# A change to a kernel

A Trainium2 kernel in raw Bass. Each change is traced through the code before it is run; then its result is given, and at the end why.

## The inputs

From the reference program:

~~~python
kernel_name = 'mk_lm_tower_d2_tok_ids1024_r4_63945b'
~~~

The reference program's inputs, by name, type and shape:

~~~text
x: int32 [16, 128]
L0_tok_domain_map: int32 [50257]
L0_tok_emb_table: float32 [50257, 256]
L0_tok_W_exp: float32 [8, 32, 256]
L0_tok_W_proj: float32 [8, 256, 32]
L0_attn_W_dq: float32 [128, 256]
L0_attn_W_uq: float32 [256, 128]
L0_attn_W_dkv: float32 [128, 256]
L0_attn_W_uk: float32 [256, 128]
L0_attn_W_uv: float32 [256, 128]
L0_attn_W_o: float32 [256, 256]
L0_ffn_gate_w: float32 [256, 8]
L0_ffn_gate_b: float32 [8]
L0_ffn_expert_w: float32 [8, 256, 256]
L0_ffn_expert_b: float32 [8, 256]
L1_attn_conv_w: float32 [256, 4]
L1_attn_in_w: float32 [64, 256]
L1_attn_in_b: float32 [64]
L1_attn_dt_w: float32 [16, 256]
L1_attn_dt_b: float32 [16]
L1_attn_tr_w: float32 [64, 16]
L1_attn_out_w: float32 [256, 64]
L1_attn_out_b: float32 [256]
L1_ffn_w_gate: float32 [704, 256]
L1_ffn_w_up: float32 [704, 256]
L1_ffn_w_down: float32 [256, 704]
~~~

## The kernel

This version passes the check below. Parts that the changes do not touch are left out, as marked.

~~~python
import concourse.bass as bass
from concourse import mybir
from contextlib import ExitStack
F32 = mybir.dt.float32
BF16 = mybir.dt.bfloat16
I32 = mybir.dt.int32
ALU = mybir.AluOpType
ACT = mybir.ActivationFunctionType
AX = mybir.AxisListType
SEQS = 16
T = 128
D = 256
KD = D // 128
DOMAINS = 8
EXPAND = 32
LATENT = 128
HEADS = 16
HS = D // HEADS
GROUP = 32
QUARTERS = 4
HPQ = HEADS // QUARTERS
EXPERTS = 8
EPQ = EXPERTS // QUARTERS
STATE = 64
RANK = 16
TAPS = 4
INNER = 704
KI = 6
BLOCK = 16
LN_EPS = 1e-5
THRESHOLD = 0.1
MASKED = -1e30
PAIRS = SEQS // 2
EXPONENT_BITS = 0x7F800000
HALF_BIT = 0x00400000
MAGIC = float(2 ** 22)
LEAST_SIZE = (1.0 + 2.0 ** -7) * 2 ** 22
GU_TILES = 2 * INNER // 128
WEIGHT_PIECES = 6
WEIGHT_STEPS = 10
GU_JOBS = (GU_TILES + 1) // 2
# ... lines 42 to 47 stand in the diff
          dt_b, tr_wT, out_wT, out_b, w_gate, w_up, w_down, out):
    ctx = ExitStack()
    with ctx:
        def sb(name, shape, dt=F32):
            return ctx.enter_context(nc.sbuf_tensor(name, shape, dt))
        def sem(name):
            return ctx.enter_context(nc.semaphore(name))
        def sems(name, count):
            return [sem(f"{name}{k}") for k in range(count)]
        hidden = sb("hidden", [T, SEQS, D])
        ids_sb = sb("ids_sb", [T, SEQS], I32)
        dom_i = sb("dom_i", [T, SEQS], I32)
        dom_f = sb("dom_f", [T, SEQS])
        dom_no = sb("dom_no", [T, DOMAINS])
        routed = sb("routed", [T, SEQS, DOMAINS])
        ident = sb("ident", [128, 128])
        ident_bf = sb("ident_bf", [128, 128], BF16)
        causal_bf = sb("causal_bf", [128, HPQ, 128], BF16)
        minus_half = sb("minus_half", [128, 1])
        ln_eps_col = sb("ln_eps_col", [128, 1])
        ones_row = sb("ones_row", [1, 128])
        wexp_sb = sb("wexp_sb", [128, KD, D])
        wproj_sb = sb("wproj_sb", [128, KD, D])
        wdq_sb = sb("wdq_sb", [128, KD, LATENT])
        wdkv_sb = sb("wdkv_sb", [128, KD, LATENT])
        keff_sb = sb("keff_sb", [LATENT, D])
        head_rows = sb("head_rows", [128, 8])
        of_parity = sb("of_parity", [128, 2])
        veff_sb = sb("veff_sb", [LATENT, D])
        uk_prod = sb("uk_prod", [LATENT, LATENT])
        gatew_sb = sb("gatew_sb", [128, KD, EXPERTS])
        gateb_sb = sb("gateb_sb", [1, EXPERTS])
        expw_sb = sb("expw_sb", [128, KD, EXPERTS, D])
        expb_sb = sb("expb_sb", [EXPERTS, D])
        convw_sb = sb("convw_sb", [128, KD, TAPS])
# ... lines 83 to 125 left out
        g_w = sb("g_w", [T, 2, EXPERTS])
        wT = sb("wT", [EXPERTS, 2, T])
        acc = sb("acc", [T, 2, D])
        acc2 = sb("acc2", [T, 2, D])
        n3_tok = sb("n3_tok", [T, 2, D])
        n3T = sb("n3T", [128, 2, KD, TAPS - 1 + T])
        dt_act = sb("dt_act", [STATE + RANK, 2, T])
        stats = sb("stats", [T, 4, 2, 6])
        meanvar = sb("meanvar", [T, 4, 2, 2])
        rstd = sb("rstd", [T, 4, 2, 1])
        proj_all = sb("proj_all", [STATE, T, SEQS])
        drive = sb("drive", [STATE, T, SEQS])
        gated_all = probs[0:STATE, 1].rearrange("p h q -> p (h q)").rearrange("p (t s) -> p t s", s=SEQS)
        u_now = sb("u_now", [STATE, SEQS])
        stT = sb("stT", [STATE + 1, 2, T])
        by_time = expw_sb[:].rearrange("p k e n -> p (k e) n")
        xa, xq, xqT = n2_tok, n3_tok, n2T
        xsize = probsT[:, 1].bitcast(BF16).rearrange("p h q -> p (h q)")[:, 0:2 * D].rearrange("p (u n) -> p u n", u=2)
        xsc = sb("xsc", [T, 2, 3, D // BLOCK])
        sil, hm = (wgu_tmp[:].rearrange("p k n -> p (k n)")[:, c * 2 * INNER:(c + 1) * 2 * INNER]
                   .rearrange("p (u n) -> p u n", u=2) for c in (0, 1))
        hsize = sb("hsize", [T, 2, INNER], BF16)
        hq = sb("hq", [T, 2, INNER])
        hqT = probsT[:].rearrange("p u h q -> p (u h) q")[:, 0:2 * KI, :].rearrange("p (u k) q -> p u k q", u=2)
        hsc = sb("hsc", [T, 2, 3, INNER // BLOCK])
        res = sb("res", [T, 2, D])
        psum = ctx.enter_context(nc.psum_tensor("psum", [128, 8, 512], F32))
        pq = psum[:, 0:4, :]
        pback = [psum[:, 4 + u, :] for u in (0, 1)]
        pfront = [psum[:, 6 + u, :] for u in (0, 1)]
        pgu = [psum[:, 3 * u:3 * u + 3, :].rearrange("p b n -> p (b n)") for u in (0, 1)]
        poutp, pxT = psum[:, 6, 0:D], psum[:, 6, D:2 * D]
        pdown = psum[:, 7, 0:D]
        ids_loaded = sem("ids_loaded")
        a_weights, a_rest = sem("a_weights"), sem("a_rest")
# ... lines 161 to 167 stand in the diff
        prep_pe = sem("prep_pe")
        prep_copied = sem("prep_copied")
        wt_pe = sem("wt_pe")
        wt_copied = sem("wt_copied")
        base_copied = sem("base_copied")
        baseT_done, xT_ready = sem("baseT_done"), sem("xT_ready")
        expand_done, masked = sem("expand_done"), sem("masked")
        maskT_done, eT_ready = sem("maskT_done"), sem("eT_ready")
        proj_done, h1_done = sem("proj_done"), sem("h1_done")
        ln_stats, ln_aggr = sems("ln_stats", 4), sems("ln_aggr", 4)
        ln_eps, ln_rstd, ln_norm = sems("ln_eps", 4), sems("ln_rstd", 4), sems("ln_norm", 4)
        xnT_done, nT_ready = sem("xnT_done"), sem("nT_ready")
        lat_done, lat_ready = sem("lat_done"), sem("lat_ready")
        q_done, q_ready = sem("q_done"), sem("q_ready")
        k_done, k_ready = sem("k_done"), sem("k_ready")
        v_done, v_ready = sem("v_done"), sem("v_ready")
        s_done, s_max, p_ready = sems("s_done", 4), sems("s_max", 4), sems("p_ready", 4)
        pt_done, pt_ready = sems("pt_done", 4), sems("pt_ready", 4)
        yT_ready, yT_back = sem("yT_ready"), sem("yT_back")
        y_done, y_rsum, y_scaled, h2_done = sem("y_done"), sem("y_rsum"), sem("y_scaled"), sem("h2_done")
        xn2T_done, n2T_ready = sem("xn2T_done"), sem("n2T_ready")
        gate_done, gate_max, gate_exp = sem("gate_done"), sem("gate_max"), sem("gate_exp")
        gate_step = sems("gate_step", 5)
        w_ready = sem("w_ready")
        wT_done, wT_ready, bias_done = sem("wT_done"), sem("wT_ready"), sem("bias_done")
        moe_done, moe_read = sems("moe_done", 4), sems("moe_read", 4)
        mix_step = sems("mix_step", 2)
        h3_done = sem("h3_done")
        xn3T_done, n3T_ready = sem("xn3T_done"), sem("n3T_ready")
        in_done, p_stored, dt_ready = sem("in_done"), sem("p_stored"), sem("dt_ready")
        delta_done, d_stored = sem("delta_done"), sem("d_stored")
        silu_done, u_ready = sem("silu_done"), sem("u_ready")
        w_step = sem("w_step")
        st_ready, outp_done, h4_done = sem("st_ready"), sem("outp_done"), sem("h4_done")
        qx = sems("qx", 9)
        xqT_done, xqT_ready = sem("xqT_done"), sem("xqT_ready")
        gu_done, sil_gate, hm_ready = sem("gu_done"), sem("sil_gate"), sem("hm_ready")
        qh = sems("qh", 9)
        hqT_done, hqT_ready = sems("hqT_done", 2), sems("hqT_ready", 2)
# ... lines 207 to 209 left out
        def wait(eng, s, value):
            if isinstance(value, int) and value <= 0:
                return
            eng.wait_ge(s, value)
# ... lines 214 to 221 left out
        def count(eng, i, u, ahead=0):
            return 2 * i + u + ahead + 1 if isinstance(i, int) else eng.snap(2 * i + (u + ahead + 1))
        AHEAD = 40
        def steps_beside(j):
            return range(min(T, AHEAD + STEPS * j), min(T, AHEAD + STEPS * (j + 1)))
# ... lines 227 to 244 left out
            (wdqr_sb[:], w_dq_rows),
            (wuq_sb[:], w_uq.rearrange("(k p) n -> p k n", p=128)),
            (wuk_sb[:], w_uk.rearrange("(k p) n -> p k n", p=128)),
            (wuv_sb[:], w_uv.rearrange("(k p) n -> p k n", p=128)),
            (woT_sb[:], w_oT.rearrange("(k p) n -> p k n", p=128)),
            (gatew_sb[:], gate_w.rearrange("(k p) n -> p k n", p=128)),
            (gateb_sb[:], gate_b),
            (expb_sb[:], expert_b),
            (convw_sb[:], conv_w.rearrange("(k p) n -> p k n", p=128)),
            (inw_sb[:], in_wT.rearrange("(k p) n -> p k n", p=128)),
            (intap[:, TAPS - 1, :, STATE:], dt_wT.rearrange("(k p) n -> p k n", p=128)),
            (inb_sb[:], in_b),
            (dtb_sb[STATE:, :], dt_b),
            (trw_sb[STATE:, :], tr_wT),
            (outw_sb[0:STATE, :], out_wT),
            (outw_sb[STATE:, :], out_b),
        ] + [(expw_sb[:, :, e, :], expert_w[e].rearrange("(k p) n -> p k n", p=128))
             for e in range(EXPERTS)]
        ATTENTION_LOADS = 10
        half = INNER // 128 * 128
        b_loads = [
            (wgu_raw[:, 0:half // 128, :], w_gate[0:half, :].rearrange("(k p) n -> p k n", p=128)),
            (wgu_raw[0:64, half // 128, :], w_gate[half:INNER, :]),
            (wgu_raw[64:128, half // 128, :], w_up[0:64, :]),
            (wgu_raw[:, half // 128 + 1:, :], w_up[64:INNER, :].rearrange("(k p) n -> p k n", p=128)),
            (wd_raw, w_down.rearrange("(k p) n -> p k n", p=128)),
        ]
        @block.sync
        def _(sp):
            sp.dma_start(ids_sb[:], ids).then_inc(ids_loaded, 16)
            for dst, src in a_loads[:ATTENTION_LOADS]:
                sp.dma_start(dst, src).then_inc(a_weights, 16)
            for dst, src in a_loads[ATTENTION_LOADS:]:
                sp.dma_start(dst, src).then_inc(a_rest, 16)
            for dst, src in b_loads:
# ... lines 280 to 286 stand in the diff
                             res[:, j % 2, :]).then_inc(stored[j % 2], 16)
            for u in (0, 1):
                sp.wait_ge(stored[u], 16 * (TILES // 2))
        @block.gpsimd
        def _(pool):
            def gather(pair):
                for b in (2 * pair, 2 * pair + 1):
                    for dst, table in ((hidden[:, b, :], emb_table), (dom_i[:, b:b + 1], domain_map)):
                        pool.indirect_dma_start(
                            out=dst, out_offset=None, in_=table,
                            in_offset=bass.IndirectOffsetOnAxis(ap=ids_sb[:, b:b + 1], axis=0)
                        ).then_inc(gathered[min(pair, 2)], 16)
            pool.wait_ge(ids_loaded, 16)
            gather(0)
            pool.memset(ident[:], 1.0).then_inc(pool_set, 1)
            pool.memset(ident_bf[:], 1.0).then_inc(pool_set, 1)
            pool.memset(causal_bf[:], 0.0).then_inc(pool_set, 1)
            pool.memset(minus_half[:], -0.5).then_inc(pool_set, 1)
            pool.memset(ln_eps_col[:], LN_EPS).then_inc(pool_set, 1)
            for d in range(DOMAINS):
                pool.memset(dom_no[:, d:d + 1], float(d)).then_inc(pool_set, 1)
            pool.wait_ge(pool_set, CONSTANTS)
            pool.affine_select(out=ident[:], in_=ident[:], compare_op=ALU.is_equal, fill=0.0, base=0,
                               pattern=[[-1, 128]], channel_multiplier=1).then_inc(pool_set, 1)
            pool.affine_select(out=ident_bf[:], in_=ident_bf[:], compare_op=ALU.is_equal, fill=0.0,
                               base=0, pattern=[[-1, 128]], channel_multiplier=1).then_inc(pool_set, 1)
            pool.affine_select(out=causal_bf[:], in_=causal_bf[:], compare_op=ALU.is_ge, fill=MASKED,
                               base=0, pattern=[[0, HPQ], [-1, 128]], channel_multiplier=1).then_inc(pool_set, 1)
            def rstd_of(k, u, n):
                pool.wait_ge(ln_aggr[k], n)
                pool.tensor_tensor(rstd[:, k, u, :], meanvar[:, k, u, 1:2], ln_eps_col[:],
                                   ALU.add).then_inc(ln_eps[k], 1)
                pool.wait_ge(ln_eps[k], n)
                pool.tensor_tensor(rstd[:, k, u, :], rstd[:, k, u, :], minus_half[:],
                                   ALU.pow).then_inc(ln_rstd[k], 1)
            def body(i, front, back):
# ... lines 323 to 325 left out
                if front:
                    if isinstance(i, int):
                        pool.wait_ge(gathered[i + 1], 64)
                    for u in (0, 1):
                        wait(pool, baseT_done, fbefore)
                        pool.tensor_copy(x_tok[:, u, :], seq(hidden, i + 1, u)).then_inc(base_copied, 1)
# ... lines 332 to 341 left out
                    rstd_of(1, 0, n[0])
                if first:
                    gather(4)
                if back:
                    rstd_of(1, 1, n[1])
                    if first:
                        gather(5)
                    rstd_of(2, 0, n[0])
                    if first:
                        gather(6)
                    rstd_of(2, 1, n[1])
                if first:
                    gather(7)
                    pool.wait_ge(gathered[2], 64 * (PAIRS - 2))
            over_pairs(pool, body)
            def states(j):
                pool.wait_ge(silu_done, STEPS * (j + 1))
                wait(pool, outp_done, j - 1)
                g, p = (x[:, STEPS * j:STEPS * (j + 1), :].rearrange("p t s -> p (t s)") for x in (gated_all, proj_all))
                pool.tensor_tensor(stT[0:STATE, j % 2, :], g, p, ALU.add).then_inc(st_ready, 1)
            def rescale(values, scales, dst, given, n):
                v3, d3 = (x.rearrange("p (b e) -> p b e", e=BLOCK) for x in (values, dst))
                pool.tensor_tensor(d3, v3, scales.unsqueeze(2).to_broadcast(list(v3.shape)),
                                   ALU.mult).then_inc(given, 1)
            def x_rescaled(j):
                u = j % 2
                pool.wait_ge(qx[7], j + 1)
                wait(pool, xqT_done, j - 1)
                rescale(xa[:, u, :], xsc[:, u, 1, :], xq[:, u, :], qx[8], j + 1)
            def h_rescaled(j):
                u = j % 2
                pool.wait_ge(qh[7], j + 1)
                wait(pool, hqT_done[1], j - 1)
                rescale(hm[:, u, :], hsc[:, u, 1, :], hq[:, u, :], qh[8], j + 1)
# ... lines 376 to 383 stand in the diff
            states(3)
            x_rescaled(2)
            rstd_of(3, 1, 4)
            states(4)
            for j in range(TILES):
                h_rescaled(j)
                if j + 4 < TILES:
                    rstd_of(3, j % 2, j + 5)
                if j + 3 < TILES:
                    x_rescaled(j + 3)
                if j + 5 < TILES:
                    states(j + 5)
        @block.tensor
        def _(pe):
            mm = nc.tensor.matmul
            pe.wait_ge(a_weights, 16 * ATTENTION_LOADS)
            for k in range(KD):
                last = mm(pfront[0][:, 0:LATENT], wuq_sb[:, k, :], wuk_sb[:, k, :],
                          start=(k == 0), stop=(k == KD - 1))
            last.then_inc(prep_pe, 1)
            for k in range(KD):
                last = mm(pback[0][:, 0:D], wuv_sb[:, k, :], woT_sb[:, k, :],
                          start=(k == 0), stop=(k == KD - 1))
            last.then_inc(prep_pe, 1)
            pe.wait_ge(prep_copied, 1)
            mm(pfront[1][:, 0:D], uk_prod[:], wdqr_sb[:], start=True, stop=True).then_inc(prep_pe, 1)
            pe.wait_ge(pool_set, CONSTANTS + 3)
            def transposes(bank, src, rows=T, chunks=KD):
                for k in range(chunks):
                    last = nc.tensor.transpose(bank[:, k * 128:k * 128 + rows], src[:, k * 128:(k + 1) * 128],
                                               ident[:])
                return last
            def body(i, front, back):
                before, n = counts(pe, i) if back else (None, None)
                fbefore, fn = counts(pe, i + 1) if front else (None, None)
                def scores(u, quarters):
                    for g in quarters:
                        if u == 0:
                            wait(pe, moe_read[g], before)
# ... lines 423 to 445 left out
                def attend(u, g):
                    pe.wait_ge(pt_ready[g], n[u])
                    if g == 0:
                        pe.wait_ge(v_ready, n[u])
                        wait(pe, d_stored, before)
# ... lines 451 to 540 left out
                if front:
                    for u in (0, 1):
                        pe.wait_ge(base_copied, fn[u])
                        wait(pe, v_ready, later(pe, fbefore, u - 1))
# ... lines 545 to 641 left out
                    experts(1, 0)
                    experts(1, 1)
                    experts(1, 2)
                    gate_transposed(1)
                    recurrence_transposed(0)
                    experts(1, 3)
                    expert_bias(1)
                if front:
                    compress(1)
                if back:
                    recurrence_inputs(0)
                if front:
                    heads(0, lat_ready, wuqT_sb, latT[:, 0, 0, :], q_done)
                    heads(1, lat_ready, wuqT_sb, latT[:, 1, 0, :], q_done)
                    heads(0, q_ready, keff_sb, latT[:, 0, 1, :], k_done)
                if back:
                    recurrence_transposed(1)
                if front:
                    heads(1, q_ready, keff_sb, latT[:, 1, 1, :], k_done)
                if back:
                    recurrence_inputs(1)
                if front:
                    values(0)
                if back:
                    delta(0)
                if front:
                    values(1)
                if back:
                    delta(1)
            pe.wait_ge(prep_copied, 4)
            pe.wait_ge(dve_set, 4)
            over_pairs(pe, body)
            pe.wait_ge(moe_read[3], SEQS)
            pe.wait_ge(d_stored, SEQS)
            pe.wait_ge(wt_copied, WEIGHT_JOBS)
# ... lines 677 to 697 stand in the diff
                for k in range(KI):
                    rows = min(128, INNER - 128 * k)
                    last = nc.tensor.transpose(pgu[u][0:rows, k * 128:(k + 1) * 128],
                                               hq[:, u, k * 128:k * 128 + rows], ident[:])
                    if k == 3:
                        last.then_inc(hqT_done[0], 1)
                last.then_inc(hqT_done[1], 1)
            def down(j):
                u = j % 2
                wait(pe, res_ready, j)
                for k in range(KI):
                    rows = min(128, INNER - 128 * k)
                    if k in (0, 4):
                        pe.wait_ge(hqT_ready[k // 4], j + 1)
                    last = mm(pdown, hqT[0:rows, u, k, :], wdT[0:rows, k, :],
                              start=(k == 0), stop=(k == KI - 1))
                last.then_inc(down_done, 1)
            outp(0)
# ... lines 716 to 733 stand in the diff
                nc.scalar.activation(dst, src, ACT.Copy, **kw).then_inc(s, 1)
            act.wait_ge(prep_pe, 1)
            copy(uk_prod[:], pfront[0][:, 0:LATENT], prep_copied)
            act.wait_ge(prep_pe, 2)
            copy(veff_sb[:], pback[0][:, 0:D], prep_copied)
            def by_chunk(dst, src):
                copy(dst.rearrange("l (c g x) -> l c g x", c=KD, x=GROUP),
                     src.rearrange("l (g c x) -> l c g x", c=KD, x=GROUP), prep_copied)
            by_chunk(wuqT_sb, wuqT_raw)
            act.wait_ge(prep_pe, 3)
            by_chunk(keff_sb[:], pfront[1][:, 0:D])
            act.wait_ge(dve_set, 6)
            def body(i, front, back):
                before, n = counts(act, i) if back else (None, None)
                fbefore, fn = counts(act, i + 1) if front else (None, None)
                def exps(u, g):
                    act.wait_ge(s_max[g], n[u])
                    if g == 0:
                        wait(act, pt_done[3], before)
                    for j in range(HPQ):
                        h = HPQ * g + j
                        last = nc.scalar.activation(probs[:, u, h, :], pq[:, g, j * T:(j + 1) * T], ACT.Exp,
                                                    bias=neg_max[:, u, h:h + 1])
                    last.then_inc(p_ready[g], 1)
                def probs_out(u, g):
                    act.wait_ge(pt_done[g], n[u])
                    copy(probsT[:, u, HPQ * g:HPQ * (g + 1), :].rearrange("p h q -> p (h q)"),
                         pq[:, g, :], pt_ready[g])
                def gate_input(u):
                    act.wait_ge(xn2T_done, n[u])
                    copy(n2T[:, u].rearrange("p k t -> p (k t)"), pback[u][:, 0:D], n2T_ready)
                def gate(u):
                    act.wait_ge(gate_max, n[u])
                    nc.scalar.activation(g_exp[:, u, :], pback[u][:, 0:EXPERTS], ACT.Exp,
                                         bias=g_small[:, u, 0:1], accum_out=g_small[:, u, 1:2]).then_inc(gate_exp, 1)
# ... lines 769 to 876 left out
            def gated(t):
                if t == 0:
                    act.wait_ge(d_stored, SEQS)
                wait(act, u_ready, t)
                nc.scalar.activation(gated_all[:, t, :], u_now[:], ACT.Silu).then_inc(silu_done, 1)
            def x_transposed(j):
                act.wait_ge(xqT_done, j + 1)
                copy(xqT[:, j % 2].rearrange("p k t -> p (k t)"), pxT, xqT_ready)
            def sizes(values, dst, steps, n):
                act.wait_ge(steps[4], n)
                nc.scalar.activation(dst, values, ACT.Abs, scale=MAGIC).then_inc(steps[5], 1)
            def x_sizes(j):
                sizes(xa[:, j % 2, :], xsize[:, j % 2, :], qx, j + 1)
            def h_sizes(j):
                sizes(hm[:, j % 2, :], hsize[:, j % 2, :], qh, j + 1)
            def silu(j):
                u = j % 2
                act.wait_ge(gu_done, j + 1)
                wait(act, hm_ready, j - 1)
                nc.scalar.activation(sil[:, u, :], pgu[u][:, 0:INNER], ACT.Silu).then_inc(sil_gate, 1)
            def h_transposed(j):
                u = j % 2
                act.wait_ge(hqT_done[0], j + 1)
                copy(hqT[:, u, 0:4, :].rearrange("p k t -> p (k t)"), pgu[u][:, 0:512], hqT_ready[0])
                act.wait_ge(hqT_done[1], j + 1)
                rows = INNER - 128 * (KI - 1)
                nc.scalar.activation(hqT[:, u, KI - 2, :], pgu[u][:, 512:640], ACT.Copy)
                copy(hqT[0:rows, u, KI - 1, :], pgu[u][0:rows, 640:768], hqT_ready[1])
            def gated_beside(steps):
                for t in steps:
                    if t + 1 < T:
                        gated(t + 1)
            for t in range(20):
                gated(t)
            x_sizes(0)
# ... lines 912 to 940 stand in the diff
            def fp4(k, src, tmp, size, sc, steps, n):
                s3, t3 = (x.rearrange("p (b e) -> p b e", e=BLOCK) for x in (src, tmp))
                def per_block(c):
                    return sc[:, c, :].unsqueeze(2).to_broadcast([s3.shape[0], s3.shape[1], BLOCK])
                if k == 5:
                    return
                if k > 0:
                    dve.wait_ge(steps[k - 1], n)
                if k == 0:
                    V.tensor_reduce(sc[:, 0, :], s3, AX.X, ALU.max, apply_absolute_value=True).then_inc(steps[0], 1)
                elif k == 1:
                    V.tensor_scalar(sc[:, 1, :], sc[:, 0, :], -1.0 / 6.0, -1e-12, ALU.mult,
                                    ALU.min).then_inc(steps[1], 1)
                elif k == 2:
                    V.tensor_scalar(sc[:, 0, :], sc[:, 1, :], -TIE_DOWN, None, ALU.mult).then_inc(steps[2], 1)
                elif k == 3:
                    V.reciprocal(sc[:, 2, :], sc[:, 0, :]).then_inc(steps[3], 1)
                elif k == 4:
                    V.tensor_tensor(t3, s3, per_block(2), ALU.mult).then_inc(steps[4], 1)
                elif k == 6:
                    V.scalar_tensor_tensor(out=tmp, in0=size, scalar=LEAST_SIZE, in1=tmp, op0=ALU.max,
                                           op1=ALU.add).then_inc(steps[6], 1)
                elif k == 7:
                    V.scalar_tensor_tensor(out=tmp, in0=size, scalar=LEAST_SIZE, in1=tmp, op0=ALU.max,
                                           op1=ALU.subtract).then_inc(steps[7], 1)
            V.memset(v_aug[:], 1.0).then_inc(dve_set, 1)
            V.memset(n3T[:], 0.0).then_inc(dve_set, 1)
            V.memset(stT[:], 1.0).then_inc(dve_set, 1)
            V.memset(ones_row[:], 1.0).then_inc(dve_set, 1)
            dve.wait_ge(pool_set, CONSTANTS + 1)
            V.tensor_reduce(head_rows[:], ident[:].rearrange("p (h d) -> p h d", d=HS), AX.X,
                            ALU.add).then_inc(dve_set, 1)
            dve.wait_ge(dve_set, 5)
            V.tensor_reduce(of_parity[:], head_rows[:].rearrange("p (g r) -> p r g", r=2), AX.X,
# ... lines 975 to 1011 left out
            def body(i, front, back):
# ... lines 1013 to 1024 left out
                def attention_out(u):
# ... lines 1026 to 1033 left out
                    V.tensor_tensor(seq(hidden, i, u), seq(hidden, i, u), y_tok[:, u, :], ALU.add).then_inc(h2_done, 1)
                    ln_stat(1, u, n[u], seq(hidden, i, u), h2_done)
# ... lines 1036 to 1058 left out
                def mix(u):
# ... lines 1060 to 1080 left out
                    V.tensor_tensor(seq(hidden, i, u), seq(hidden, i, u), acc[:, u, :], ALU.add).then_inc(h3_done, 1)
                    ln_stat(2, u, n[u], seq(hidden, i, u), h3_done)
# ... lines 1083 to 1101 left out
                def weights(k):
# ... lines 1103 to 1115 left out
                    elif k == 1:
                        V.tensor_scalar(w_sc[:, 1, :], w_sc[:, 0, :], 1.0 / 6.0, 1e-12, ALU.mult,
                                        ALU.max).then_inc(w_step, 1)
                    elif k == 2:
                        V.tensor_scalar(w_sc[:, 0, :], w_sc[:, 1, :], TIE_DOWN, None, ALU.mult).then_inc(w_step, 1)
                    elif k == 3:
                        V.reciprocal(w_sc[:, 2, :], w_sc[:, 0, :]).then_inc(w_step, 1)
                    elif k == 4:
                        V.tensor_tensor(t3, r3, per_block(2), ALU.mult).then_inc(w_step, 1)
                    elif k == 5:
                        V.tensor_scalar(w_mag.bitcast(I32), w_tmp.bitcast(I32), EXPONENT_BITS, HALF_BIT,
                                        ALU.bitwise_and, ALU.bitwise_or).then_inc(w_step, 1)
                    elif k == 6:
                        V.tensor_scalar(w_mag, w_mag, 1.5, MAGIC, ALU.max, ALU.mult).then_inc(w_step, 1)
                    elif k == 7:
                        V.tensor_tensor(w_tmp, w_tmp, w_mag, ALU.add).then_inc(w_step, 1)
                    elif k == 8:
                        V.tensor_tensor(w_tmp, w_tmp, w_mag, ALU.subtract).then_inc(w_step, 1)
                    elif k == 9:
# ... lines 1135 to 1159 left out
                if front:
                    for u in (0, 1):
                        dve.wait_ge(proj_done, fn[u])
                        V.scalar_tensor_tensor(out=seq(hidden, i + 1, u), in0=pfront[u][:, 0:D], scalar=0.1,
                                               in1=seq(hidden, i + 1, u), op0=ALU.mult, op1=ALU.add).then_inc(h1_done, 1)
                        ln_stat(0, u, fn[u], seq(hidden, i + 1, u), h1_done)
                    for u in (0, 1):
                        ln_apply(0, u, fn[u], seq(hidden, i + 1, u), n_tok[:, u, :])
                if back:
                    attention_out(0)
                    ln_apply(1, 0, n[0], seq(hidden, i, 0), n2_tok[:, 0, :])
                    gate(0)
                    gate_weights(0)
                    attention_out(1)
                    ln_apply(1, 1, n[1], seq(hidden, i, 1), n2_tok[:, 1, :])
                    mix(0)
                    gate(1)
                    gate_weights(1)
                    ln_apply(2, 0, n[0], seq(hidden, i, 0), n3_tok[:, 0, :])
                    mix(1)
                    projected(0)
                    ln_apply(2, 1, n[1], seq(hidden, i, 1), n3_tok[:, 1, :])
                    for k in range(4, 9):
                        weights(k)
                    projected(1)
                if front:
                    values(0)
                if back:
                    deltas(0)
                if front:
                    values(1)
                if back:
                    deltas(1)
                    weights(9)
                if not back:
                    taps()
                if isinstance(i, int) and i == 0:
                    route(2)
            over_pairs(dve, body)
            dve.wait_ge(d_stored, SEQS)
            def advance(t):
                if t + 1 < T:
                    dve.wait_ge(silu_done, t + 1)
# ... lines 1203 to 1210 stand in the diff
            def x_aggregate(j):
                ln_aggregate(3, j % 2, j + 1)
            def x_norm(j):
                wait(dve, qx[8], j - 1)
                ln_apply(3, j % 2, j + 1, by_time[:, j, :], xa[:, j % 2, :])
            def x_fp4(k, j):
                u = j % 2
                if k == 0:
                    dve.wait_ge(ln_norm[3], j + 1)
                fp4(k, xa[:, u, :], xa[:, u, :], xsize[:, u, :], xsc[:, u], qx, j + 1)
            def h_product(j):
                u = j % 2
                dve.wait_ge(sil_gate, j + 1)
                wait(dve, qh[8], j - 1)
                V.tensor_tensor(hm[:, u, :], sil[:, u, :], pgu[u][:, INNER:2 * INNER],
                                ALU.mult).then_inc(hm_ready, 1)
            def h_fp4(k, j):
                u = j % 2
                if k == 0:
                    dve.wait_ge(hm_ready, j + 1)
                fp4(k, hm[:, u, :], hm[:, u, :], hsize[:, u, :], hsc[:, u], qh, j + 1)
            def result(j):
# ... lines 1233 to 1287 stand in the diff
                beside = steps_beside(j)
                def advance_beside(x):
# ... lines 1290 to 1334 stand in the diff
    import concourse.bacc as bacc
    from concourse.bass_utils import run_bass_kernel_spmd
    x = {k: np.asarray(v) for k, v in inputs.items()}
    p = "L0_attn_"
    laid = {
        "ids": x["x"].T,
        "domain_map": x["L0_tok_domain_map"].reshape(-1, 1),
        "emb_table": x["L0_tok_emb_table"],
        "w_expand": x["L0_tok_W_exp"].reshape(DOMAINS * EXPAND, D).T,
        "w_project": x["L0_tok_W_proj"].transpose(0, 2, 1).reshape(DOMAINS * EXPAND, D),
        "w_dq": x[p + "W_dq"].T,
        "w_uqT": x[p + "W_uq"].T,
        "w_dq_rows": x[p + "W_dq"],
        "w_dkv": x[p + "W_dkv"].T,
        "w_uq": x[p + "W_uq"],
        "w_uk": x[p + "W_uk"],
        "w_uv": x[p + "W_uv"],
        "w_oT": x[p + "W_o"].T,
        "gate_w": x["L0_ffn_gate_w"],
        "gate_b": x["L0_ffn_gate_b"].reshape(1, -1),
        "expert_w": x["L0_ffn_expert_w"],
        "expert_b": x["L0_ffn_expert_b"],
        "conv_w": x["L1_attn_conv_w"],
        "in_wT": x["L1_attn_in_w"].T,
        "in_b": x["L1_attn_in_b"].reshape(-1, 1),
        "dt_wT": x["L1_attn_dt_w"].T,
        "dt_b": x["L1_attn_dt_b"].reshape(-1, 1),
        "tr_wT": x["L1_attn_tr_w"].T,
        "out_wT": x["L1_attn_out_w"].T,
        "out_b": x["L1_attn_out_b"].reshape(1, -1),
        "w_gate": x["L1_ffn_w_gate"],
        "w_up": x["L1_ffn_w_up"],
        "w_down": x["L1_ffn_w_down"],
    }
    nc = bacc.Bacc("TRN2", target_bir_lowering=False, num_devices=1)
# ... lines 1370 to 1374 left out
    args.append(nc.dram_tensor("result", (SEQS, T, D), F32, kind="ExternalOutput").ap())
    tower(nc, *args)
    r = run_bass_kernel_spmd(nc, [arrays], core_ids=[0])
    return r.results[0]["result"]
~~~

## The check

Each version is built for the chip and then run in the instruction-level simulator with its race detector on. The run must end, and the outputs must be finite and agree with the reference within bounds. A version can fail by a data race, a semaphore race, a deadlock, NaN or inf, wrong values, a read of memory that it has not written, or a refusal by the build. The simulator fills memory that was never written with NaN and refuses most reads of bytes that still belong to an earlier tile.

## Change 1, to the kernel above

~~~diff
--- before.py
+++ after.py
@@ -42,6 +42,7 @@
 WEIGHT_JOBS = GU_JOBS + KI // 2
 STEPS = 8
 TILES = T // STEPS
+TURNED_ALONE = 5
 TIE_DOWN = 1.0 + 2.0 ** -22
 def tower(nc, ids, domain_map, emb_table, w_expand, w_project, w_dq, w_uqT, w_dq_rows, w_dkv,
           w_uq, w_uk, w_uv, w_oT, gate_w, gate_b, expert_w, expert_b, conv_w, in_wT, in_b, dt_wT,
@@ -161,7 +162,7 @@
         b_weights = sem("b_weights")
         gathered = sems("gathered", 3)
         stored = sems("stored", 2)
-        turned = sems("turned", 3)
+        turned = sems("turned", TURNED_ALONE + 1)
         pool_set = sem("pool_set")
         dve_set = sem("dve_set")
         route_step = sem("route_step")
@@ -280,7 +281,7 @@
                 sp.dma_start(dst, src).then_inc(b_weights, 16)
             sp.wait_ge(h3_done, SEQS)
             for j in range(TILES):
-                sp.dma_start(by_time[:, j, :], hidden[STEPS * j:STEPS * (j + 1), :, :]).then_inc(turned[min(j, 2)], 16)
+                sp.dma_start(by_time[:, j, :], hidden[STEPS * j:STEPS * (j + 1), :, :]).then_inc(turned[min(j, TURNED_ALONE)], 16)
             for j in range(TILES):
                 sp.wait_ge(res_ready, j + 1)
                 sp.dma_start(out[:, STEPS * j:STEPS * (j + 1), :].rearrange("s t d -> t s d"),
@@ -376,8 +377,8 @@
             states(0)
             rstd_of(3, 0, 1)
             states(1)
+            x_rescaled(0)
             rstd_of(3, 1, 2)
-            x_rescaled(0)
             states(2)
             x_rescaled(1)
             rstd_of(3, 0, 3)
@@ -677,21 +678,25 @@
             def outp(j):
                 pe.wait_ge(st_ready, j + 1)
                 wait(pe, h4_done, j)
-                wait(pe, xqT_ready, j - 2 if j > 3 else j - 1)
+                wait(pe, xqT_ready, j - 1)
                 mm(poutp, stT[:, j % 2, :], outw_sb[:], start=True, stop=True).then_inc(outp_done, 1)
             def x_transposed(j):
                 pe.wait_ge(qx[8], j + 1)
-                pe.wait_ge(h4_done, min(j + 3, TILES) if j > 1 else j + 2)
+                pe.wait_ge(h4_done, min(j + 2, TILES))
                 transposes(pxT, xq[:, j % 2, :]).then_inc(xqT_done, 1)
-            def gate_up(j):
+            def gate_up(j, banks):
                 u = j % 2
-                pe.wait_ge(xqT_ready, j + 1)
-                for c in range(3):
+                for c in banks:
+                    if c == banks[0]:
+                        pe.wait_ge(xqT_ready, j + 1)
+                    if c < 2:
+                        wait(pe, hqT_ready[c], j - 1)
                     c0, c1 = c * 512, min((c + 1) * 512, 2 * INNER)
                     for k in range(KD):
                         last = mm(pgu[u][:, c0:c1], xqT[:, u, k, :], wguT[:, k, c0:c1],
                                   start=(k == 0), stop=(k == KD - 1))
-                last.then_inc(gu_done, 1)
+                if 1 in banks:
+                    last.then_inc(gu_done, 1)
             def h_transposed(j):
                 u = j % 2
                 pe.wait_ge(qh[8], j + 1)
@@ -716,18 +721,25 @@
             outp(1)
             x_transposed(0)
             outp(2)
-            gate_up(0)
+            gate_up(0, (0, 1, 2))
             x_transposed(1)
             outp(3)
+            gate_up(1, (0, 1, 2))
+            x_transposed(2)
+            outp(4)
             for j in range(TILES):
-                if j + 4 < TILES:
-                    outp(j + 4)
-                if j + 1 < TILES:
-                    gate_up(j + 1)
+                h_transposed(j)
                 if j + 2 < TILES:
-                    x_transposed(j + 2)
-                h_transposed(j)
-                down(j)
+                    gate_up(j + 2, (2, 0))
+                if j + 3 < TILES:
+                    x_transposed(j + 3)
+                if j + 2 < TILES:
+                    gate_up(j + 2, (1,))
+                if j + 5 < TILES:
+                    outp(j + 5)
+                if j > 0:
+                    down(j - 1)
+            down(TILES - 1)
         @block.scalar
         def _(act):
             def copy(dst, src, s, **kw):
@@ -912,29 +924,33 @@
             for t in range(20, 25):
                 gated(t)
             x_transposed(0)
-            for t in range(25, 29):
-                gated(t)
+            gated(25)
+            gated(26)
             x_sizes(1)
-            for t in range(29, 37):
+            for t in range(27, 34):
                 gated(t)
             x_sizes(2)
+            for t in range(34, AHEAD):
+                gated(t)
             silu(0)
             x_transposed(1)
-            for t in range(37, AHEAD + 1):
-                gated(t)
+            gated(AHEAD)
             for j in range(TILES):
                 beside = steps_beside(j)
-                gated_beside(beside[0:3])
+                if j > 0:
+                    h_transposed(j - 1)
+                gated_beside(beside[0:2])
+                if j + 2 < TILES:
+                    x_transposed(j + 2)
+                gated_beside(beside[2:5])
                 h_sizes(j)
-                gated_beside(beside[3:4])
+                gated_beside(beside[5:6])
                 if j + 3 < TILES:
                     x_sizes(j + 3)
-                gated_beside(beside[4:8])
+                gated_beside(beside[6:8])
                 if j + 1 < TILES:
                     silu(j + 1)
-                if j + 2 < TILES:
-                    x_transposed(j + 2)
-                h_transposed(j)
+            h_transposed(TILES - 1)
         @block.vector
         def _(dve):
             V = nc.vector
@@ -1203,8 +1219,10 @@
                     V.tensor_tensor(u_now[:], gated_all[:, t, :], drive[:, t, :], ALU.add).then_inc(u_ready, 1)
             def add_outp(j):
                 dve.wait_ge(outp_done, j + 1)
-                if j <= 2:
-                    dve.wait_ge(turned[j], 16 * (TILES - 2) if j == 2 else 16)
+                if j < TURNED_ALONE:
+                    dve.wait_ge(turned[j], 16)
+                elif j == TURNED_ALONE:
+                    dve.wait_ge(turned[j], 16 * (TILES - TURNED_ALONE))
                 V.tensor_tensor(by_time[:, j, :], poutp, by_time[:, j, :], ALU.add).then_inc(h4_done, 1)
             def x_stats(j):
                 ln_stats_of(3, j % 2, j + 1, by_time[:, j, :], h4_done)
@@ -1233,55 +1251,49 @@
                 dve.wait_ge(down_done, j + 1)
                 wait(dve, stored[j % 2], 16 * (j // 2))
                 V.tensor_tensor(res[:, j % 2, :], pdown, by_time[:, j, :], ALU.add).then_inc(res_ready, 1)
-            for t in range(11):
+            for t in range(13):
                 advance(t)
             add_outp(0)
-            advance(11)
+            advance(13)
             x_stats(0)
-            advance(12)
+            advance(14)
             x_aggregate(0)
-            advance(13)
-            advance(14)
+            advance(15)
+            advance(16)
             x_norm(0)
-            for k in range(5):
-                x_fp4(k, 0)
-                advance(15 + k)
-            add_outp(1)
-            advance(20)
-            x_fp4(6, 0)
-            x_stats(1)
-            advance(21)
-            x_fp4(7, 0)
-            x_aggregate(1)
-            advance(22)
-            advance(23)
-            x_norm(1)
-            for k in range(5):
-                x_fp4(k, 1)
-                advance(24 + k)
-            add_outp(2)
-            advance(29)
-            x_fp4(6, 1)
-            x_stats(2)
-            advance(30)
-            x_fp4(7, 1)
-            x_aggregate(2)
-            advance(31)
-            advance(32)
-            x_norm(2)
-            for k in range(5):
-                x_fp4(k, 2)
-                if k < 4:
-                    advance(33 + k)
+            ahead = iter(range(17, AHEAD))
+            def advance_next():
+                for t in ahead:
+                    advance(t)
+                    break
+            for m in range(3):
+                x_fp4(0, m)
+                advance_next()
+                x_fp4(1, m)
+                x_fp4(2, m)
+                advance_next()
+                x_fp4(3, m)
+                x_fp4(4, m)
+                advance_next()
+                if m < 2:
+                    add_outp(m + 1)
+                    advance_next()
+                x_fp4(6, m)
+                if m < 2:
+                    x_stats(m + 1)
+                x_fp4(7, m)
+                advance_next()
+                if m < 2:
+                    x_aggregate(m + 1)
+                    advance_next()
+                    advance_next()
+                    x_norm(m + 1)
+            for t in ahead:
+                advance(t)
             h_product(0)
             add_outp(3)
-            advance(37)
-            x_fp4(6, 2)
             x_stats(3)
-            advance(38)
-            x_fp4(7, 2)
             x_aggregate(3)
-            advance(39)
             x_norm(3)
             for j in range(TILES):
                 third, fourth = j + 3 < TILES, j + 4 < TILES
@@ -1290,45 +1302,43 @@
                     for t in beside[x:x + 1]:
                         advance(t)
                 h_fp4(0, j)
+                advance_beside(0)
                 if third:
                     x_fp4(0, j + 3)
+                advance_beside(1)
                 h_fp4(1, j)
-                advance_beside(0)
                 h_fp4(2, j)
+                advance_beside(2)
                 if third:
                     x_fp4(1, j + 3)
                 h_fp4(3, j)
-                advance_beside(1)
+                advance_beside(3)
                 if third:
                     x_fp4(2, j + 3)
+                advance_beside(4)
                 h_fp4(4, j)
-                advance_beside(2)
+                advance_beside(5)
                 if third:
                     x_fp4(3, j + 3)
                     x_fp4(4, j + 3)
+                advance_beside(6)
+                h_fp4(6, j)
+                advance_beside(7)
+                h_fp4(7, j)
                 if fourth:
                     add_outp(j + 4)
-                advance_beside(3)
-                h_fp4(6, j)
-                if fourth:
                     x_stats(j + 4)
-                advance_beside(4)
-                h_fp4(7, j)
-                if fourth:
                     x_aggregate(j + 4)
-                if j > 0:
-                    result(j - 1)
-                advance_beside(5)
                 if third:
                     x_fp4(6, j + 3)
-                advance_beside(6)
-                if third:
                     x_fp4(7, j + 3)
-                advance_beside(7)
+                if j > 1:
+                    result(j - 2)
                 if fourth:
                     x_norm(j + 4)
                 if j + 1 < TILES:
                     h_product(j + 1)
+            result(TILES - 2)
             result(TILES - 1)
 def kernel(**inputs):
     import numpy as np
~~~

### Trace

1. The diff in order:
   - Constant `TURNED_ALONE = 5`.
   - `turned` grows from 3 to 6 semaphores.
   - SP increments `turned[min(j, 5)]`.
   - Pool: `x_rescaled(0)` moves ahead of `rstd_of(3, 1, 2)`.
   - PE: new waits in `outp` and `x_transposed` (bank 6); `gate_up` takes a bank list (banks 0-5) and waits on `hqT_ready`; `down` runs one tile late (bank 7).
   - ACT: `h_transposed(j - 1)` opens an iteration, and `x_transposed(j + 2)` and the size steps move.
   - DVE: `add_outp` waits, the prefix order and the loop order change; `result(j - 2)` replaces `result(j - 1)`.

2. `turned`. Tiles 0 to 4 give 16 each on their own semaphore. Tiles 5 to 15 are eleven DMAs, 176 on `turned[5]`. `add_outp(5)` waits for `16 * (16 - 5)` = 176, the full sum, so no partial completions can satisfy it. Later tiles follow it on DVE. The listed semaphores stay under the 256 on the core, of which some are reserved, with three more.

3. Bank 6 holds both `poutp` and `pxT`. Can two engines meet there? PE order is outp0, outp1, xT0, outp2, gu0, xT1, outp3, gu1, xT2, outp4, then per trip xT(j+3) before outp(j+5).
   - xT(j) waits `h4_done` j+2, so DVE has read outp(j+1).
   - outp(k) waits `xqT_ready` k-1, so ACT has copied xT(k-2), and `h4_done` k.
   - Numbers: xT0 needs 2, outp2 needs `xqT_ready` 1, xT3 needs `h4_done` 5 and outp5 needs `xqT_ready` 4. At the end xT15 needs min(17,16) = 16.

   Every access to bank 6 is in one chain.

4. pgu banks. Tile j+2 reuses the three banks of tile j. `h_transposed(j)` waits `qh[8]` j+1, which follows `h_product(j)` and hence `silu(j)`, so all reads of gate and up values are over.
   - Bank 2 is untouched by the transposes (columns 0 to 767), so writing it first is free.
   - Bank 0 is written after `hqT_ready[0]` reaches (j+2)-1 = j+1, the copy of columns 0:512.
   - Bank 1 is written after `hqT_ready[1]` reaches j+1. That increment sits on the last ACT copy, and the unmarked copy of 512:640 precedes it. The Trainium skill's PSUM page says the ScalarE queue is strict FIFO.
   - Tiles 0 and 1 skip these waits (values -1 and 0) and write fresh banks after the `moe_read`, `d_stored` and `wt_copied` waits.

5. Does `gu_done` rise before all banks are ready? The call `(2, 0)` does not increment, and `(1,)` does, after the other two in program order. The call `(0, 1, 2)` increments on bank 2, its last. The Trainium skill's TensorE page says matmuls start and end in order, so the count means all three. Each bank has its own `start` group of two matmuls, closed before anything else goes to that bank.

6. xqT slots. ACT writes `xqT[(j+3)%2]` after xT(j+3), which PE issues after both parts of gate_up(j+1) in trip j-1. The split gate_up(j+2, (1,)) that follows reads the other slot; xT(j+4), which would allow overwriting it, comes one trip later. In the prefix xT2 follows gate_up(0).

7. hqT and pdown. ACT writes `hqT[j%2]` after hT(j). PE issued down(j-2) at the end of trip j-1, before hT(j). `down(j)` waits `res_ready` j, so DVE has read bank 7. Results are 0 to 13 for j = 2 to 15, then 14 and 15; downs are 0 to 14 in the loop and 15 after it. Every tile occurs once.

8. Prefix liveness: does any queue order close a cycle? `advance(t)` needs gated(t), which needs advance(t-1).
   - DVE runs 0-12, add_outp0, 13-16, x_norm0. Round 0 takes steps 17 to 23, round 1 takes 24 to 30, round 2 takes 31 to 34, and the rest is 35 to 39.
   - `x_fp4(4, 0)` precedes advance 19, so `x_sizes(0)` after gated(19) is met before advance 20.
   - add_outp1 needs states(1), silu 16, met.
   - advance 25 needs gated(25) behind ACT xT0, which needs `qx[8]` 1 and `h4_done` 2, both supplied in round 0.
   - advance 27 needs `x_sizes(1)`, whose `qx[4]` 2 precedes advance 26.
   - In round 2 `x_fp4(6, 2)` needs `x_sizes(2)` after gated(33), which needs only advance 32.
   - add_outp3 needs outp3 with `xqT_ready` 2, ACT xT1 after silu(0). silu(0) needs gate_up(0), already free to run.

9. Pool move: x_norm(1) needs `rstd_of(3, 1, 2)`, now behind `x_rescaled(0)`, which waits `qx[7]` 1. `x_fp4(7, 0)` stands earlier in round 0 on DVE, so it closes.

10. Loop trip 0. ACT runs gated 41, 42, xT2 (needs add_outp3, done), 43-45, then h_sizes(0).
    - `h_fp4(4, 0)` follows advance 44, which needs gated 44 only. Advance 45 uses gated 45, issued before h_sizes.
    - gated 46 comes before x_sizes(3), and advance 46 follows `x_fp4(4, 3)`.
    - Then gated 47, 48 and silu(1) with `gu_done` 2, from the prefix.
    - add_outp(4) needs outp4, `xqT_ready` 3, given by ACT xT2.
    - x_norm(4) needs Pool `rstd_of(3, 0, 5)` after h_rescaled(0), supplied by `h_fp4(7, 0)`.

11. Later trips. gu(j+2, (2, 0)) on PE needs ACT hT(j), the first item of ACT trip j+1; ACT reaches it after silu(j+1), which needs gu(j+1, (1,)) of PE trip j-1. outp(j+5) needs ACT xT(j+3) in trip j+1, before DVE trip j+1 asks for add_outp(j+5). DVE result(j-2) needs down(j-2), PE trip j-1, whose outp(j+4) DVE has already consumed. The loop is acyclic. For j = 10 `beside` is 120 to 127 and the guard stops at gated(127), serving states(15) at 128; for j above 10 the slices are empty.

12. SBUF reuse. `x_norm(j)` waits `qx[8]` j-1, so xa and xsc of tile j-2 have been used. `x_rescaled` waits `xqT_done` j-1 for xq. meanvar of slot u is rewritten by `x_aggregate(j)` after DVE's wait in `x_fp4(0, j-2)` for `ln_norm[3]` j-1, the x_norm of tile j-2; rstd is rewritten by Pool, which waits `ln_aggr[3]` j+1 from that `x_aggregate(j)`. `x_stats` between `x_fp4(6)` and `x_fp4(7)` touches other buffers, and each step keeps its own wait. No operand's engine or dtype changes.

13. Nothing found fails. The riskiest new access is gate_up's write to bank 0 and bank 1 of a set ACT is still draining; `wait(pe, hqT_ready[c], j - 1)` closes it. Forecast: the version runs to its end with matching values.

Verdict before the run: it passes the check (chance of passing: 91 in 100).

### Result

The version passed the check. It also gave the right result on a Trainium2 chip.

## Why change 1 passed

A near version deadlocked:

~~~text
DeadlockException: Deadlock detected!
simulate(): machine quiescent with 53 timeline(s) still parked — deadlock:
  core 0 I-105: parked on SemWait { wait: SyncWait { sync_type: semaphore, id: 253, ant_name: Some("res_ready"), wait_mode: sem_ge_imm, wait_value: Some(1), wait_reg: None }, receive_overhead_ns: 0 }
  core 0 I-1548: parked on SemWait { wait: SyncWait { sync_type: semaphore, id: 235, ant_name: Some("xqT_ready"), wait_mode: sem_ge_imm, wait_value: Some(2), wait_reg: None }, receive_overhead_ns: 29 }
[cut]
~~~

From that version to this one:

~~~diff
--- before.py
+++ after.py
@@ -1262,29 +1262,32 @@
             advance(16)
             x_norm(0)
-            t = 17
+            ahead = iter(range(17, AHEAD))
+            def advance_next():
+                for t in ahead:
+                    advance(t)
+                    break
             for m in range(3):
                 x_fp4(0, m)
-                advance(t)
+                advance_next()
                 x_fp4(1, m)
                 x_fp4(2, m)
-                advance(t + 1)
+                advance_next()
                 x_fp4(3, m)
                 x_fp4(4, m)
-                advance(t + 2)
+                advance_next()
                 if m < 2:
                     add_outp(m + 1)
-                    advance(t + 3)
+                    advance_next()
                 x_fp4(6, m)
                 if m < 2:
                     x_stats(m + 1)
                 x_fp4(7, m)
-                advance(t + 4)
+                advance_next()
                 if m < 2:
                     x_aggregate(m + 1)
-                    advance(t + 5)
-                    advance(t + 6)
+                    advance_next()
+                    advance_next()
                     x_norm(m + 1)
-                    t += 7
-            for t in range(t + 5, AHEAD):
+            for t in ahead:
                 advance(t)
             h_product(0)
~~~

The easiest place to break is the hand-interleaved prefix on the vector queue. `advance(t)` waits `silu_done` t + 1, and `gated(t)` waits `u_ready` t, so every step must be issued once, in order.

The near version numbered steps by offset. Its last round (m = 2, t = 31) ran 31, 32, 33, skipped `advance(t + 3)` because of `if m < 2`, then ran `advance(t + 4)`, which is 35. Step 34 never ran. `u_ready` stood at 34 after steps 0 to 33, so `gated(34)` passed and `gated(35)` could not. `advance(35)` waited for `silu_done` 36.

ACT reaches `x_transposed(1)` only after the gated steps up to 39 and `silu(0)`. That fits I-1548, likely `outp(3)`, parked on `xqT_ready` 2, and I-105, likely the first output store, on `res_ready` 1. The two parked waits in the cut message do not name the `u_ready` and `silu_done` pair.

Here `ahead = iter(range(17, AHEAD))` gives each number once. The rounds take 17 to 23, 24 to 30 and 31 to 34, and `for t in ahead:` takes 35 to 39. The rule comes from the code: both counts rise by one per step, so a missing step starves both queues.

The trace in hindsight. The forecast was right. Step 8 decided it: it counted round 2 as 31 to 34 and the rest as 35 to 39, exactly the sequence the near version broke by omitting 34. Steps 9 to 11 extend the same cross-queue trace through the Pool move and the loop, and the completed run settles the liveness they argued. The bank 6 chain in step 3 and the `hqT_ready` waits in step 4 agree with a clean race check; variants without those waits were not run. The chip's right result is a separate observation.

To carry over. When a change interleaves a counted recurrence by hand with conditional stages, list the step numbers actually issued in each round, above all the last, and confirm that none is skipped where a conditional call drops out.
